# Reworked tail of the down projection: four-deep residual and output staging, queued evacuation of finished accumulators, and a new set of buffers for the final layer norm

A Trainium2 kernel in raw Bass for eight cores, reviewed for correctness before it was run.

## The reference

~~~python
import numpy as np
import jax
import jax.numpy as jnp
def _softmax(x, axis=-1):
    return jax.nn.softmax(x, axis=axis)
def _gelu(x):
    return jax.nn.gelu(x, approximate=True)
def _silu(x):
    return jax.nn.silu(x)
def _sigmoid(x):
    return jax.nn.sigmoid(x)
def _layernorm(x, axis=-1, eps=1e-5):
    m = jnp.mean(x, axis=axis, keepdims=True)
    v = jnp.var(x, axis=axis, keepdims=True)
    return (x - m) / jnp.sqrt(v + eps)
def _scatter_add(tgt, idx, src, axis=0):
    return tgt.at[idx].add(src)
def _segment_sum(src, seg, n):
    return jax.ops.segment_sum(src, seg, n)
kernel_name = 'mk_seq_postln_d1_jaxref_2048_66e469'
def setup_inputs(seed: int = 0):
    np.random.seed(seed)
    _w = jnp.asarray
    def _L0_attn_setup():
        import jax, jax.numpy as jnp
        import numpy as np
        B, S, E, H, G = (2, 2048, 2048, 16, 4)
        D = E // H
        key = jax.random.key(seed)
        ks = jax.random.split(key, 7)
        scale = 1.0 / np.sqrt(E)
        x = jax.random.normal(ks[0], (B, S, E), dtype=jnp.float32)
        Wq = jax.random.normal(ks[1], (H, E, D), dtype=jnp.float32) * scale
        bq = jax.random.normal(ks[2], (H, D), dtype=jnp.float32) * 0.02
        Wk = jax.random.normal(ks[3], (G, E, D), dtype=jnp.float32) * scale
        bk = jax.random.normal(ks[4], (G, D), dtype=jnp.float32) * 0.02
        Wv = jax.random.normal(ks[5], (G, E, D), dtype=jnp.float32) * scale
        bv = jax.random.normal(ks[6], (G, D), dtype=jnp.float32) * 0.02
        return {'x': x, 'Wq': Wq, 'bq': bq, 'Wk': Wk, 'bk': bk, 'Wv': Wv, 'bv': bv}
    _L0_attn_in = _L0_attn_setup()
    def _L0_ffn_setup():
        import jax, jax.numpy as jnp
        import numpy as np
        HIDDEN = 2048
        INTER = 8192
        SCALE = 64.0
        def fwht(x):
            orig_shape = x.shape
            n = orig_shape[-1]
            x = x.reshape(-1, n)
            h = 1
            while h < n:
                x = x.reshape(-1, n // (2 * h), 2, h)
                a, b = (x[:, :, 0, :], x[:, :, 1, :])
                x = jnp.stack([a + b, a - b], axis=2).reshape(-1, n)
                h *= 2
            return (x / jnp.sqrt(jnp.asarray(n, x.dtype))).reshape(orig_shape)
        key = jax.random.key(seed)
        ks = jax.random.split(key, 8)
        inp = jax.random.normal(ks[0], (4, 2048, HIDDEN), dtype=jnp.float32)
        SU_ug = jnp.where(jax.random.bernoulli(ks[1], 0.5, (HIDDEN,)), 1.0, -1.0).astype(jnp.float32)
        SU_dp = jnp.where(jax.random.bernoulli(ks[2], 0.5, (INTER,)), 1.0, -1.0).astype(jnp.float32)
        Wscale_ug = jax.random.uniform(ks[3], (2 * INTER,), jnp.float32, 0.5, 1.5)
        Wscale_dp = jax.random.uniform(ks[4], (HIDDEN,), jnp.float32, 0.5, 1.5)
        W_up = jax.random.normal(ks[5], (INTER, HIDDEN), dtype=jnp.float32) * 0.02
        W_gate = jax.random.normal(ks[6], (INTER, HIDDEN), dtype=jnp.float32) * 0.02
        W_down = jax.random.normal(ks[7], (HIDDEN, INTER), dtype=jnp.float32) * 0.02
        return {'input': inp, 'SU_ug': SU_ug, 'SU_dp': SU_dp, 'Wscale_ug': Wscale_ug, 'Wscale_dp': Wscale_dp, 'W_up': W_up, 'W_gate': W_gate, 'W_down': W_down}
    _L0_ffn_in = _L0_ffn_setup()
    _d = {
        "L0_attn_x": _L0_attn_in["x"],
        "L0_attn_Wq": _L0_attn_in["Wq"],
        "L0_attn_bq": _L0_attn_in["bq"],
        "L0_attn_Wk": _L0_attn_in["Wk"],
        "L0_attn_bk": _L0_attn_in["bk"],
        "L0_attn_Wv": _L0_attn_in["Wv"],
        "L0_attn_bv": _L0_attn_in["bv"],
        "L0_ffn_SU_ug": _L0_ffn_in["SU_ug"],
        "L0_ffn_SU_dp": _L0_ffn_in["SU_dp"],
        "L0_ffn_Wscale_ug": _L0_ffn_in["Wscale_ug"],
        "L0_ffn_Wscale_dp": _L0_ffn_in["Wscale_dp"],
        "L0_ffn_W_up": _L0_ffn_in["W_up"],
        "L0_ffn_W_gate": _L0_ffn_in["W_gate"],
        "L0_ffn_W_down": _L0_ffn_in["W_down"],
    }
    _x0 = _d["L0_attn_x"]
    _d["L0_attn_x"] = jax.random.normal(jax.random.fold_in(jax.random.key(seed), 1), (2, 4096, 2048), dtype=_x0.dtype)
    del _x0
    return _d
def reference(L0_attn_x, L0_attn_Wq, L0_attn_bq, L0_attn_Wk, L0_attn_bk, L0_attn_Wv, L0_attn_bv, L0_ffn_SU_ug, L0_ffn_SU_dp, L0_ffn_Wscale_ug, L0_ffn_Wscale_dp, L0_ffn_W_up, L0_ffn_W_gate, L0_ffn_W_down):
    def _L0_attn_ref(x, Wq, bq, Wk, bk, Wv, bv):
        import jax, jax.numpy as jnp
        import numpy as np
        B, S, E, H, G = (2, 2048, 2048, 16, 4)
        D = E // H
        h, e, d = Wq.shape
        g = Wk.shape[0]
        per = h // g
        s = x.shape[1]
        q = jnp.einsum('bse,hed->bhsd', x, Wq) + bq[None, :, None, :]
        kg = jnp.einsum('bse,ged->bgsd', x, Wk) + bk[None, :, None, :]
        vg = jnp.einsum('bse,ged->bgsd', x, Wv) + bv[None, :, None, :]
        k = jnp.repeat(kg, per, axis=1)
        v = jnp.repeat(vg, per, axis=1)
        scores = jnp.einsum('bhqd,bhkd->bhqk', q, k) * (1.0 / np.sqrt(d))
        causal = jnp.triu(jnp.ones((s, s), dtype=bool), k=1)
        scores = jnp.where(causal[None, None, :, :], -jnp.inf, scores)
        attn = jax.nn.softmax(scores, axis=-1)
        out = jnp.einsum('bhqk,bhkd->bhqd', attn, v)
        return out.transpose(0, 2, 1, 3).reshape(x.shape[0], s, h * d)
    def _L0_ffn_ref(input, SU_ug, SU_dp, Wscale_ug, Wscale_dp, W_up, W_gate, W_down):
        import jax, jax.numpy as jnp
        import numpy as np
        HIDDEN = 2048
        INTER = 8192
        SCALE = 64.0
        def fwht(x):
            orig_shape = x.shape
            n = orig_shape[-1]
            x = x.reshape(-1, n)
            h = 1
            while h < n:
                x = x.reshape(-1, n // (2 * h), 2, h)
                a, b = (x[:, :, 0, :], x[:, :, 1, :])
                x = jnp.stack([a + b, a - b], axis=2).reshape(-1, n)
                h *= 2
            return (x / jnp.sqrt(jnp.asarray(n, x.dtype))).reshape(orig_shape)
        n = SU_ug.shape[0]
        x = input.reshape(-1, n)
        x = fwht(x * SU_ug) / SCALE
        x_up = x @ W_up.T * (Wscale_ug[:INTER] * SCALE)
        x_gate = x @ W_gate.T * (Wscale_ug[INTER:] * SCALE)
        x = jax.nn.silu(x_gate) * x_up
        x = fwht(x * SU_dp) / SCALE
        x = x @ W_down.T * (Wscale_dp * SCALE)
        return x.reshape(input.shape)
    x = L0_attn_x
    x = _layernorm(x + _L0_attn_ref(x, L0_attn_Wq, L0_attn_bq, L0_attn_Wk, L0_attn_bk, L0_attn_Wv, L0_attn_bv), axis=-1)
    x = _layernorm(x + _L0_ffn_ref(x, L0_ffn_SU_ug, L0_ffn_SU_dp, L0_ffn_Wscale_ug, L0_ffn_Wscale_dp, L0_ffn_W_up, L0_ffn_W_gate, L0_ffn_W_down), axis=-1)
    return x
~~~

## The kernel before

This version passed the check below.

Parts that the change does not touch are left out, as marked.

~~~python
import math
from collections import defaultdict, deque
from contextlib import ExitStack
import numpy as np
import concourse.bass as bass
import concourse.mybir as mybir
from concourse.bass_utils import run_bass_kernel_spmd
F32 = mybir.dt.float32
BF16 = mybir.dt.bfloat16
AF = mybir.ActivationFunctionType
ALU = mybir.AluOpType
B, S, E, H, G, D = 2, 4096, 2048, 16, 4, 128
INTER = 8192
T = 1024
HT = 512
KC = E // 128
IC = INTER // 128
NBLK = S // 512
NT = T // 128
VW = 130
CEXP = 30.0
EPS = 1e-5
INV_SQRT_D = 1.0 / math.sqrt(D)
C64R2 = 64.0 * math.sqrt(2.0)
K1 = 1024
O_KT = 0
O_V = 32 * K1
O_XS = O_V + 32 * 4 * VW * 2
O_WQ = O_XS + 48 * K1
O_HSU = O_WQ + 8 * K1
O_BV = O_HSU + 4 * K1
assert O_BV + 2 * K1 <= 128 * K1
O_XQ = 128 * K1
O_UN = 152 * K1
O_T2 = 160 * K1
ARENA = 192 * K1
O_E = O_XS
O_Q = O_E + 12 * K1
O_XR = O_Q + 6 * K1
O_HB = O_XR + 12 * K1
O_HT = O_HB + 2 * K1
O_F1 = O_HT + 2 * K1
O_NM = O_F1 + 4 * K1
O_DG = O_NM + 2 * K1
assert O_DG + 4 * K1 <= O_WQ
O_WD = [O_T2, O_T2 + 8 * K1, O_XQ, O_XQ + 8 * K1, O_XQ + 16 * K1, O_T2 + 16 * K1]
O_WROW = O_T2 + 24 * K1
O_HR = O_UN
O_H2 = O_UN + 4 * K1
CH_W = [256, 512, 512, 512, 256]
CH_E = [0, 256, 768, 1280, 1792]
CH_P = [0, 4, 12, 20, 28]
NPIECE = 32
def hadamard(n):
    h = np.array([[1.0]])
    while h.shape[0] < n:
        h = np.block([[h, h], [h, -h]])
    return h
class Prog:
# ... lines 60 to 62 left out
    def sem(self, *names):
        for name in names:
            self.h[name] = self.stack.enter_context(self.nc.semaphore(name))
# ... lines 66 to 79 left out
def build_nc():
    nc = bass.Bass("TRN2", target_bir_lowering=False)
    def din(name, shape):
        return nc.dram_tensor(name, shape, F32, kind="ExternalInput")
    xkv = din("xkv", [NBLK, 128, KC * 512])
    xq = din("xq", [KC, 128, T])
    xtok = din("xtok", [H, 128, T])
    WqT = din("WqT", [H, 128, KC * 128])
    WkT = din("WkT", [128, KC * 512])
    WvT = din("WvT", [128, KC * 512])
    bq_col = din("bq_col", [128, H])
    bk_col = din("bk_col", [128, G])
    bv_row = din("bv_row", [128, G * D])
    WupT = din("WupT", [IC, 128, KC * 128])
    WgateT = din("WgateT", [IC, 128, KC * 128])
    WdownP = din("WdownP", [NPIECE, 128, 4096])
    su_ug = din("su_ug", [128, KC])
    su_dp = din("su_dp", [128, IC])
    ws_up = din("ws_up", [128, IC])
    ws_gate = din("ws_gate", [128, IC])
    ws_dp = din("ws_dp", [128, E])
    mask_in = din("mask_in", [128, 128])
    h128_in = din("h128_in", [128, 128])
    st1_in = din("st1_in", [128, 128])
    st2_in = din("st2_in", [128, 128])
    ident_in = din("ident_in", [128, 128])
    out = nc.dram_tensor("out", [NT, 128, E], F32, kind="ExternalOutput")
    scr_h1 = nc.dram_tensor("scr_h1", [NT, 128, E], F32, kind="Internal")
    scr_h2 = nc.dram_tensor("scr_h2", [NT, 128, E], F32, kind="Internal")
    with ExitStack() as stack:
        e = stack.enter_context
        p = Prog(nc, stack)
        p.sem("pe", "dv", "ac", "pl", "cst", "cw", "xq")
        p.sem(*[f"xk{i}" for i in range(3)], *[f"x0{i}" for i in range(8)],
              *[f"x1{i}" for i in range(4)], *[f"wk{i}" for i in range(8)],
              *[f"wv{i}" for i in range(8)], "wq0", "wq1",
              *[f"xr{i}" for i in range(3)], *[f"hs{i}" for i in range(3)],
              *[f"f1{i}" for i in range(4)], *[f"ug{i}" for i in range(3)],
              *[f"b1{i}" for i in range(4)], *[f"wd{i}" for i in range(6)], "wrow",
              *[f"hr{i}" for i in range(3)], *[f"h2s{i}" for i in range(3)],
              *[f"fe{i}" for i in range(NT)], *[f"o{i}" for i in range(NT)])
        AR = e(nc.sbuf_tensor("AR", [128, ARENA // 2], BF16))
        PS = e(nc.psum_tensor("PS", [128, 4096], F32))
        def vb(off, n):
            return AR[:, off // 2: off // 2 + n]
        def vf(off, n):
            return AR[:, off // 2: off // 2 + 2 * n].bitcast(F32)
        def bank(b, lo=0, hi=512):
            return PS[:, b * 512 + lo: b * 512 + hi]
        def sb(name, n, dt=F32):
            return e(nc.sbuf_tensor(name, [128, n], dt))
        maskb, h128, st1, st2, ident = (sb(n, 128, BF16) for n in (
            "maskb", "h128", "st1", "st2", "ident"))
        ones_f = sb("ones_f", 128)
        a_b = sb("a_b", T)
        stat = sb("stat", NT * H * 6)
        mv = sb("mv", NT * 2)
        a_col, lncol = sb("a_col", NT), sb("lncol", NT)
        rcp = sb("rcp", 4)
        mv2, r2, nmr2 = sb("mv2", NT * 2), sb("r2", NT), sb("nmr2", NT)
        wmt = sb("wmt", KC * 128, BF16)
        bqc, bkc = sb("bqc", H), sb("bkc", G)
        suug, sudp = sb("suug", KC), sb("sudp", IC)
        wsup, wsgt = sb("wsup", IC), sb("wsgt", IC)
        scombo, sgate = sb("scombo", IC), sb("sgate", IC)
        hs_sc = sb("hs_sc", KC)
        negc, epsc = sb("negc", 1), sb("epsc", 1)
        sy, gp, pe, dv, ac = nc.sync, nc.gpsimd, nc.tensor, nc.vector, nc.scalar
        def mm(o, lhsT, rhs, start, stop):
            return pe.matmul(o, lhsT, rhs, start=start, stop=stop, skip_group_check=True)
        KT = [vb(O_KT + g * 8 * K1, S) for g in range(G)]
        V = [vb(O_V + t * 4 * VW * 2, 4 * VW) for t in range(S // 128)]
        vall = vb(O_V, (S // 128) * 4 * VW)
        xs = [vb(O_XS + i * 16 * K1, KC * 512) for i in range(3)]
        wk_sb, wv_sb = vb(O_T2, KC * 512), vb(O_T2 + 16 * K1, KC * 512)
        bvr = vf(O_BV, G * D)
        xqb = vb(O_XQ, KC * T)
        wq_sb = [vb(O_WQ + i * 4 * K1, KC * 128) for i in range(2)]
        hsu = [vb(O_HSU + c * 256, 128) for c in range(KC)]
        wm = [wmt[:, j * 128:(j + 1) * 128] for j in range(KC)]
        eb = [vb(O_E + i * 2 * K1, 1024) for i in range(6)]
        Qs = [vb(O_Q + i * 2 * K1, T) for i in range(3)]
        xr = [vf(O_XR + i * 4 * K1, T) for i in range(3)]
        hb = [vb(O_HB + i * K1, HT) for i in range(2)]
        hT = [vb(O_HT + i * K1, HT) for i in range(2)]
        f1s = [vb(O_F1 + i * K1, HT) for i in range(4)]
        nmb = vb(O_NM, T)
        dg = [vf(O_DG + i * 2 * K1, HT) for i in range(2)]
        t2 = [vb(O_T2 + h * 16 * K1, KC * HT) for h in range(2)]
        bt = [vb(h * 64 * K1, IC * HT) for h in range(2)]
        wup = [vb(O_XQ + i * 8 * K1, KC * 128) for i in range(3)]
        wgt = [vb(O_XQ + i * 8 * K1 + 4 * K1, KC * 128) for i in range(3)]
        gsl = [vb(O_UN + i * K1, HT) for i in range(2)]
        av = [vb(O_UN + 2 * K1 + i * K1, HT) for i in range(2)]
        b1 = [vb(O_UN + 4 * K1 + i * K1, HT) for i in range(4)]
        for dst, src in [(bkc[:, :], bk_col), (bvr, bv_row), (bqc[:, :], bq_col),
                         (suug[:, :], su_ug), (sudp[:, :], su_dp), (wsup[:, :], ws_up),
                         (wsgt[:, :], ws_gate)]:
            cst = p.inc(sy.dma_start(dst, src[:, :]), "cst", 16)
        def piece(dst, src, q, parts, name):
            n = KC * 512 // parts
            return p.inc(gp.dma_start(dst[:, q * n:(q + 1) * n], src[:, q * n:(q + 1) * n]),
                         f"{name}{q}", 16)
        x_tok = [None] * NBLK
        x0, x1, wkt, wvt = [], [], [], []
        for q in range(8):
            x0.append(piece(xs[0], xkv[0], q, 8, "x0"))
            wkt.append(piece(wk_sb, WkT, q, 8, "wk"))
            wvt.append(piece(wv_sb, WvT, q, 8, "wv"))
        for q in range(4):
            x1.append(piece(xs[1], xkv[1], q, 4, "x1"))
        def x_load(b, free):
            p.w(gp, free)
            x_tok[b] = p.inc(gp.dma_start(xs[b % 3], xkv[b][:, :]), f"xk{b % 3}", 16)
        x_load(2, None)
        for dst, src in [(maskb, mask_in), (h128, h128_in), (st1, st1_in), (st2, st2_in),
                         (ident, ident_in)]:
            cw = p.inc(gp.dma_start(dst[:, :], src[:, :]), "cw", 16)
        dv.memset(ones_f[:, :], 1.0)
        dv.memset(negc[:, :], -CEXP)
        p.inc(dv.memset(epsc[:, :], EPS), "dv")
        vones = p.inc(dv.memset(vall.rearrange("p (n c) -> p n c", c=VW)[:, :, D:D + 1], 1.0),
                      "dv")
        supad = a_b[:, 0:512].bitcast(BF16)
        z0 = p.inc(dv.memset(supad, 0.0), "dv")
        made = {}
        def small_constants():
            p.w(dv, cst)
            p.inc(dv.tensor_scalar(sgate[:, :], wsgt[:, :], C64R2, None, ALU.mult), "dv")
            t = p.inc(dv.tensor_scalar(scombo[:, :], wsup[:, :], C64R2 * C64R2, None,
                                       ALU.mult), "dv")
            p.w(dv, t, z0)
            p.inc(dv.tensor_tensor(scombo[:, :], scombo[:, :], sudp[:, :], ALU.mult), "dv")
            for h in range(8):
                made["sup"] = p.inc(dv.tensor_copy(
                    supad[:, h * 128 + h * 16: h * 128 + h * 16 + 16], suug[:, :]), "dv")
            p.w(dv, cw)
            for c in range(KC):
                made["hsu"] = p.inc(dv.tensor_scalar(hsu[c], h128[:, :], suug[:, c:c + 1], None,
                                                     ALU.mult), "dv")
        free = [None] * 8
        kv_n = [0]
        def evac_k(bk, tok, g, b):
            p.w(ac, cst, tok)
            free[bk] = p.inc(ac.activation(KT[g][:, b * 512:(b + 1) * 512], bank(bk),
                                           AF.Identity, bias=bkc[:, g:g + 1], scale=1.0), "ac")
        def evac_v(bk, tok, t_):
            p.w(dv, cst, tok)
            free[bk] = p.inc(dv.tensor_tensor(
                V[t_].rearrange("p (g c) -> p g c", c=VW)[:, :, 0:D],
                bank(bk).rearrange("p (g d) -> p g d", d=D),
                bvr.rearrange("p (g d) -> p g d", d=D), ALU.add), "dv")
        def k_mm(bk, g, x, kc):
            return mm(bank(bk), wk_sb[:, kc * 512 + g * 128: kc * 512 + (g + 1) * 128],
# ... lines 234 to 237 left out
        for b in range(NBLK):
            x = xs[b % 3]
            if b < 2:
# ... lines 241 to 243 left out
                for q in range(parts):
                    lo, hi = per * q, per * (q + 1)
                    p.w(pe, toks[q], *(wkt[lo // 2:(hi + 1) // 2]))
                    for g in range(4):
                        p.w(pe, free[g])
                        for kc in range(lo, hi):
                            last[g] = k_mm(g, g, x, kc)
                        if q == parts - 1:
                            evac_k(g, p.inc(last[g], "pe"), g, b)
                    p.w(pe, *(wvt[lo // 2:(hi + 1) // 2]))
                    for tt in range(4):
                        p.w(pe, free[4 + tt])
                        for kc in range(lo, hi):
                            last[tt] = v_mm(4 + tt, tt, x, kc)
                        if q == parts - 1:
                            ptok = p.inc(last[tt], "pe")
                            evac_v(4 + tt, ptok, b * 4 + tt)
            else:
                p.w(pe, x_tok[b])
                for g in range(4):
# ... lines 264 to 269 left out
                for tt in range(4):
# ... lines 271 to 273 left out
                    for kc in range(KC):
                        inst = v_mm(bk, tt, x, kc)
                    ptok = p.inc(inst, "pe")
                    evac_v(bk, ptok, b * 4 + tt)
            if b + 3 < NBLK:
                x_load(b + 3, ptok)
            if b == 2:
                small_constants()
# ... lines 282 to 284 left out
            if b == 4:
# ... lines 286 to 294 left out
                for j in range(KC):
                    wm_tok = p.inc(dv.tensor_scalar(wm[j], st1[:, :], hs_sc[:, j:j + 1], None,
                                                    ALU.mult), "dv")
        hsu_tok = made["hsu"]
        kv_done = ptok
        kv_ac, kv_dv = ("ac", p.n["ac"]), ("dv", p.n["dv"])
        wq_tok, wq_free = [None] * H, [None, None]
# ... lines 302 to 305 left out
        def q_mm(bk, h, hf, kc):
            if kc == 0:
                p.w(pe, xq_tok, wq_tok[h], free[bk])
            return mm(bank(bk), wq_sb[h % 2][:, kc * 128:(kc + 1) * 128],
                      xqb[:, kc * T + hf * HT: kc * T + hf * HT + HT], kc == 0, kc == KC - 1)
        def q_evac(bk, h, hf, tok):
            p.w(dv, tok, cst)
            free[bk] = q_tok[h][hf] = p.inc(dv.tensor_scalar(
                Qs[h % 3][:, hf * HT:(hf + 1) * HT], bank(bk), bqc[:, h:h + 1], None,
                ALU.add), "dv")
            if hf == 1:
                wq_free[h % 2] = tok
# ... lines 318 to 320 left out
        def xr_load(h):
            p.w(sy, kv_done)
            if h >= 3:
                p.w(sy, *xr_free[h - 3])
            xr_tok[h] = p.inc(sy.dma_start(xr[h % 3], xtok[h][:, :]), f"xr{h % 3}", 16)
        for h in range(3):
            xr_load(h)
# ... lines 328 to 335 left out
        for n, (h, hf) in enumerate(halves):
            np_ = 8 if hf == 0 else 16
            for P in range(np_):
                r = P - 8 * hf
                steps.append((n, h, hf, P, r, max(0, 64 * r), P == 0, P == np_ - 1))
        NS = len(steps)
        LO = 3
# ... lines 343 to 346 left out
        due = defaultdict(list)
        items, fast = deque(), deque()
        h1_half, hb_tok, hT_tok = {}, {}, {}
        state = {"cur": None, "budget": 0.0, "n": 0}
        mask2 = maskb[:, :].rearrange("p (k j) -> p k j", k=2)
        o_off = [0, 256, 512, 768]
        def emit_S(i):
# ... lines 354 to 357 left out
            if i >= 2:
                p.w(pe, e_tok[i - 2][0])
            else:
                p.w(pe, kv_ac, kv_dv)
            for k2 in range(2):
# ... lines 363 to 454 left out
        def norm_cols(hf):
# ... lines 456 to 468 left out
            for q in range(4):
                state["dgm", hf] = p.inc(dv.tensor_scalar(
                    dg[0][:, q * 128:(q + 1) * 128], ident[:, :],
                    mv[:, 8 * hf + 2 * q: 8 * hf + 2 * q + 1], -1.0, ALU.mult, ALU.mult), "dv")
            p.w(dv, state["acol", hf], state.get("dg1"))
            for q in range(4):
                state["dga", hf] = p.inc(dv.tensor_scalar(
                    dg[1][:, q * 128:(q + 1) * 128], ident[:, :],
                    a_col[:, 4 * hf + q:4 * hf + q + 1], None, ALU.mult), "dv")
        def row_mm(hf, which, bk):
            p.w(pe, state[("dgm", "dga")[which], hf], free[bk])
            return mm(bank(bk), ones_f[:, :], dg[which], True, True)
        def row_mean(hf, bk, tok):
            state["dg0"] = tok
            p.w(dv, tok)
            free[bk] = state["nm", hf] = p.inc(dv.tensor_copy(
                nmb[:, hf * HT:(hf + 1) * HT], bank(bk)), "dv")
        def row_scale(hf, bk, tok):
            state["dg1"] = tok
            p.w(dv, tok, hs_pe)
            free[bk] = state["a", hf] = p.inc(dv.tensor_copy(
                a_b[:, hf * HT:(hf + 1) * HT], bank(bk)), "dv")
        t2_tok = [[None] * KC for _ in range(2)]
        def st1_mm(hf, j, bk):
            p.w(pe, f1_tok[2 * hf], f1_tok[2 * hf + 1], state["nm", hf], wm_tok, free[bk])
            mm(bank(bk), st1[:, :], t2[hf][:, j * HT:(j + 1) * HT], True, False)
            return mm(bank(bk), wm[j], nmb[:, hf * HT:(hf + 1) * HT], False, True)
        def st1_evac(hf, j, bk, tok):
            p.w(dv, tok, state["a", hf])
            free[bk] = t2_tok[hf][j] = p.inc(dv.tensor_tensor(
                t2[hf][:, j * HT:(j + 1) * HT], bank(bk), a_b[:, hf * HT:(hf + 1) * HT],
                ALU.mult), "dv")
        def add_item(ready, cost, mms, done, first=False):
            (fast if first else items).append((ready, cost, mms, done))
        def q_item(h, hf, ready):
            add_item(ready, 1.0, [lambda bk, kc=kc: q_mm(bk, h, hf, kc) for kc in range(KC)],
                     lambda bk, tok: q_done(bk, h, hf, tok))
        def q_done(bk, h, hf, tok):
            q_evac(bk, h, hf, tok)
            if hf == 1 and h + 2 < H:
                wq_load(h + 2)
            if hf == 1 and h == H - 1:
                for c in range(3):
                    ug_load(c)
        def run_items(i, quota):
            state["i"] = i
            state["budget"] = min(state["budget"] + quota, 4.0)
            while state["budget"] >= 1.0:
                if state["cur"] is None:
                    line = next((x for x in (fast, items) if x and x[0][0] <= i), None)
                    if line is None:
                        return
                    state["cur"] = [line.popleft(), 0, 6 + state["n"] % 2]
                    state["n"] += 1
                (ready, cost, mms, done), k, bk = state["cur"]
                inst = mms[k](bk)
                state["budget"] -= cost
                if k + 1 == len(mms):
                    state["cur"] = None
                    done(bk, p.inc(inst, "pe"))
                else:
                    state["cur"][1] += 1
        first_step = {}
        for i, s_ in enumerate(steps):
            first_step.setdefault((s_[1], s_[2]), i)
        for h in range(1, H):
            for hf in range(2):
                q_item(h, hf, first_step[(max(h - 2, 0), 0)])
        ug_tok, ug_free = [None] * IC, [None] * 3
        def ug_load(c):
            p.w(gp, ug_free[c % 3], ("pe", p.n["pe"]) if c < 3 else None)
            p.inc(gp.dma_start(wup[c % 3], WupT[c][:, :]), f"ug{c % 3}", 16)
            ug_tok[c] = p.inc(gp.dma_start(wgt[c % 3], WgateT[c][:, :]), f"ug{c % 3}", 16)
# ... lines 542 to 552 left out
        def norm_A():
# ... lines 554 to 558 left out
            for j in range(KC):
                add_item(lastA + 12 + j // 2, 2.0, [lambda bk, j=j: st1_mm(0, j, bk)],
                         lambda bk, t_, j=j: st1_evac(0, j, bk, t_))
        due[lastA + LO + 4].append(norm_A)
        for i in range(NS + LO):
            if i < NS:
# ... lines 565 to 577 left out
            if i < NS:
                emit_mask(i)
        while items or fast or state["cur"]:
            run_items(10 ** 9, 4.0)
        assert not due
# ... lines 583 to 592 left out
        b1_tok = [None] * 4
        pend = deque()
        seen = defaultdict(int)
        nB = len(halves) - 1
        insert = defaultdict(list)
        def one(bk, f_mms, f_done):
            for f_mm in f_mms:
                inst = f_mm(bk)
            f_done(bk, p.inc(inst, "pe"))
        insert[(0, 8)].append(lambda: one(
            6, [lambda bk, q=q: tr_mm(nB, q, bk) for q in range(4)],
            lambda bk, t_: (tr_evac(nB, bk, t_), norm_cols(1))))
        insert[(0, 16)].append(lambda: one(7, [lambda bk: f1_mm(nB, 15, bk)],
                                           lambda bk, t_: f1_evac(nB, 15, 1, bk, t_)))
        insert[(1, 0)].append(lambda: one(6, [lambda bk: row_mm(1, 0, bk)],
                                          lambda bk, t_: row_mean(1, bk, t_)))
        insert[(1, 4)].append(lambda: one(7, [lambda bk: row_mm(1, 1, bk)],
                                          lambda bk, t_: row_scale(1, bk, t_)))
        for j in range(KC):
            k = 16 + 4 * j
            insert[(1 + min(k // 32, 1), k % 32 if k < 64 else 31)].append(
                lambda j=j: one(6 + j % 2, [lambda bk: st1_mm(1, j, bk)],
                                lambda bk, t_: st1_evac(1, j, bk, t_)))
        def stage1(u, c, hf, tok):
# ... lines 617 to 620 left out
            av_free[k] = t_
            s_ = 2 * hf + c % 2
            p.w(dv, t_, b1_free[s_])
            free[bk] = t_ = p.inc(dv.tensor_copy(b1[s_], bank(bk)), "dv")
            p.w(sy, t_)
            if u < 4:
                p.w(sy, att_pe, *xr_free[15], *xr_free[14], *xr_free[13])
            for g in range(2):
                b1_free[s_] = b1_tok[s_] = p.inc(sy.dma_start(
                    bt[hf][g * 64 + c: g * 64 + c + 1, :].rearrange("a (j t) -> a j t", j=IC),
                    b1[s_][g * 64:(g + 1) * 64, :]), f"b1{s_}", 16)
        wd_tok, wd_free = [None] * NPIECE, [None] * NPIECE
        wd = [vb(O_WD[k % 6], 4096) for k in range(NPIECE)]
        def wd_load(k, *toks):
            p.w(gp, *toks, wd_free[k - 6] if k >= 6 else None)
            wd_tok[k] = p.inc(gp.dma_start(wd[k], WdownP[k][:, :]), f"wd{k % 6}", 16)
        for u, (c, hf) in enumerate(order):
# ... lines 638 to 640 left out
            for kc in range(KC):
# ... lines 642 to 645 left out
                inst = mm(bank(k), wup[r][:, kc * 128:(kc + 1) * 128],
                          t2[hf][:, kc * HT:(kc + 1) * HT], kc == 0, kc == KC - 1)
            up_tok = p.inc(inst, "pe")
            if pend:
                stage1(*pend.popleft())
            p.w(pe, free[2 + k])
            for kc in range(KC):
                for fn in insert.pop((u, 16 + kc), []):
                    fn()
                inst = mm(bank(2 + k), wgt[r][:, kc * 128:(kc + 1) * 128],
                          t2[hf][:, kc * HT:(kc + 1) * HT], kc == 0, kc == KC - 1)
            gt = p.inc(inst, "pe")
            seen[c] += 1
            if seen[c] == 2:
                ug_free[r] = gt
                if c + 3 < IC:
                    ug_load(c + 3)
            if (c, hf) == (IC - 1, 0):
                t2A_done = gt
            p.w(ac, gt, gsl_free[k])
            at = p.inc(ac.activation(gsl[k], bank(2 + k), AF.Silu, bias=0.0,
                                     scale=sgate[:, c:c + 1]), "ac")
            free[2 + k] = at
            p.w(dv, at, up_tok, av_free[k])
            t_ = p.inc(dv.scalar_tensor_tensor(av[k], bank(k), scombo[:, c:c + 1], gsl[k],
                                               ALU.mult, ALU.mult), "dv")
            free[k] = gsl_free[k] = t_
            pend.append((u, c, hf, t_))
            if u == len(order) - 2:
                wd_load(0, t2A_done)
                wd_load(1, t2A_done)
        stage1(*pend.popleft())
        assert not insert
        ffn_pe = gt
        for k in range(2, 6):
            wd_load(k, ffn_pe)
        end_ffn = [("dv", p.n["dv"]), ("pe", p.n["pe"]), ("ac", p.n["ac"]), *b1_tok]
        wrow = vf(O_WROW, E)
        p.w(sy, ffn_pe)
        wrow_tok = p.inc(sy.dma_start(wrow, ws_dp[:, :]), "wrow", 16)
        hr = [vf(O_HR, HT), vf(O_HR + 2 * K1, HT), a_b[:, 0:HT]]
        h2 = [vf(O_H2, HT), vf(O_H2 + 2 * K1, HT), a_b[:, HT:T]]
        outs = [(c, t) for c in range(5) for t in range(NT)]
        hr_tok, hr_free, h2_free = [None] * len(outs), [None] * 3, [[], [], []]
        acc_free = list(free)
        def hr_load(k):
            c, t = outs[k]
            p.w(sy, *(end_ffn if k < 3 else []), hr_free[k % 3],
                *[(f"hs{i}", p.n[f"hs{i}"]) for i in range(3)])
            hr_tok[k] = p.inc(sy.dma_start(
                hr[k % 3][:, 0:CH_W[c]], scr_h1[t][:, CH_E[c]:CH_E[c] + CH_W[c]]),
                f"hr{k % 3}", 16)
        for k in range(3):
            hr_load(k)
        def bts(hf, j, lo=0, hi=HT):
            return bt[hf][:, j * HT + lo: j * HT + hi]
        n2 = [0]
        def second(hf, j):
            bk = 4 + n2[0] % 4
            n2[0] += 1
            p.w(pe, b1_tok[2 * hf], b1_tok[2 * hf + 1], acc_free[bk])
            t_ = p.inc(mm(bank(bk), st2[:, :], bts(hf, j), True, True), "pe")
            if n2[0] % 2:
                p.w(dv, t_)
                acc_free[bk] = p.inc(dv.tensor_copy(bts(hf, j), bank(bk)), "dv")
            else:
                p.w(ac, t_)
                acc_free[bk] = p.inc(ac.copy(bts(hf, j), bank(bk)), "ac")
            return acc_free[bk]
        def wd_part(c, f):
            w = CH_W[c]
            k = CH_P[c] + f * w // 4096
            lo = f * w % 4096
            return k, wd[k][:, lo:lo + w]
        def acc_of(c, t):
            if c == 0:
                return t // 2, 256 * (t % 2)
            if c == 4:
                return 4 + t % 4, 0
            return (t + 4) % 8, 0
        def down_mm(c, t, f):
            bk, lo = acc_of(c, t)
            k, wpart = wd_part(c, f)
            p.w(pe, wd_tok[k])
            if f == 0:
                p.w(pe, acc_free[bk])
            return mm(bank(bk, lo, lo + CH_W[c]), bts(t // 4, f, (t % 4) * 128,
                                                      (t % 4 + 1) * 128), wpart,
                      f == 0 and lo == 0, f == IC - 1)
        st_pieces = 8
        def h2_stats(t, c, tile, tok):
            p.w(dv, tok)
            for i in range(CH_W[c] // 256):
                o_ = (t * st_pieces + CH_E[c] // 256 + i) * 6
                t_ = p.inc(dv.bn_stats(stat[:, o_:o_ + 6], tile[:, i * 256:(i + 1) * 256]), "dv")
            return t_
        def h2_make(k, dst, tok):
            c, t = outs[k]
            w = CH_W[c]
            bk, lo = acc_of(c, t)
            p.w(dv, tok, wrow_tok)
            t_ = p.inc(dv.tensor_tensor(dst, bank(bk, lo, lo + w), wrow[:, CH_E[c]:CH_E[c] + w],
                                        ALU.mult), "dv")
            acc_free[bk] = t_
            p.w(dv, t_, hr_tok[k])
            t_ = p.inc(dv.scalar_tensor_tensor(dst, hr[k % 3][:, 0:w], a_col[:, t:t + 1], dst,
                                               ALU.mult, ALU.add), "dv")
            hr_free[k % 3] = t_
            if k + 3 < len(outs):
                hr_load(k + 3)
            return t_
        def down_out(k, tok):
            c, t = outs[k]
            dst = h2[k % 3][:, 0:CH_W[c]]
            p.w(dv, *h2_free[k % 3])
            t_ = h2_make(k, dst, tok)
            p.w(sy, t_)
            st = p.inc(sy.dma_start(scr_h2[t][:, CH_E[c]:CH_E[c] + CH_W[c]], dst),
                       f"h2s{k % 3}", 16)
            h2_free[k % 3] = [st, h2_stats(t, c, dst, t_)]
        LAG2, SKEW = 3, 16
        ev = [[None] * IC, [None] * IC]
        pieces_loaded = 6
        def group(c, g, f):
            nonlocal pieces_loaded
            if c == 0:
                p.w(pe, ev[g][f])
            for t in range(4 * g, 4 * g + 4):
                inst = down_mm(c, t, f)
                if f == IC - 1 and (c > 0 or t % 2):
                    ptok = p.inc(inst, "pe")
                    for t_ in ((t,), (t - 1, t))[c == 0]:
                        down_out(NT * c + t_, ptok)
            k, _ = wd_part(c, f)
            if g == 1 and (f + 1) * CH_W[c] % 4096 == 0:
                wd_free[k] = ptok if f == IC - 1 else p.inc(inst, "pe")
                if k + 6 < NPIECE:
                    wd_load(k + 6)
        for c in range(4):
            lag = LAG2 if c == 0 else 0
            for i in range(IC + SKEW + lag):
                if c == 0:
                    for hf in range(2):
                        if 0 <= i - SKEW * hf < IC:
                            ev[hf][i - SKEW * hf] = second(hf, i - SKEW * hf)
                for g in range(2):
                    f = i - lag - SKEW * g
                    if 0 <= f < IC:
                        group(c, g, f)
        stores = [(f"h2s{i}", p.n[f"h2s{i}"]) for i in range(3)]
        fb = [vf(O_WD[2], E), vf(O_WD[3], E), vf(O_WD[2], E), vf(O_WD[3], E),
              *[vf(i * 8 * K1, E) for i in range(4)]]
        fe_tok, o_tok2 = [None] * NT, [None] * NT
        fb_ready = [wd_free[26], wd_free[27]] + [None] * 6
        W3 = CH_E[4]
        def fetch(t):
            p.w(sy, fb_ready[t], *stores)
            fe_tok[t] = p.inc(sy.dma_start(fb[t][:, 0:W3], scr_h2[t][:, 0:W3]), f"fe{t}", 16)
        def final(t, tok):
            F = fb[t]
            p.w(dv, fb_ready[t])
            h2t = h2_make(NT * 4 + t, F[:, W3:E], tok)
            s_ = h2_stats(t, 4, F[:, W3:E], h2t)
            p.w(dv, s_)
            o_ = t * st_pieces * 6
            t_ = p.inc(dv.bn_aggr(mv2[:, 2 * t:2 * t + 2], stat[:, o_:o_ + st_pieces * 6]), "dv")
            p.w(ac, t_)
            l_ = p.inc(ac.activation(r2[:, t:t + 1], mv2[:, 2 * t + 1:2 * t + 2], AF.Ln,
                                     bias=epsc[:, 0:1], scale=1.0), "ac")
            p.w(ac, l_)
            r_ = p.inc(ac.activation(r2[:, t:t + 1], r2[:, t:t + 1], AF.Exp, scale=-0.5), "ac")
            p.w(dv, r_)
            n_ = p.inc(dv.scalar_tensor_tensor(nmr2[:, t:t + 1], mv2[:, 2 * t:2 * t + 1], -1.0,
                                               r2[:, t:t + 1], ALU.mult, ALU.mult), "dv")
            p.w(ac, n_, fe_tok[t], h2t)
            lo = p.inc(ac.activation(F[:, 0:896], F[:, 0:896], AF.Identity,
                                     bias=nmr2[:, t:t + 1], scale=r2[:, t:t + 1]), "ac")
            p.w(dv, n_, fe_tok[t])
            hi = p.inc(dv.tensor_scalar(F[:, 896:E], F[:, 896:E], r2[:, t:t + 1],
                                        nmr2[:, t:t + 1], ALU.mult, ALU.add), "dv")
            p.w(sy, hi)
            p.inc(sy.dma_start(out[t][:, 896:E], F[:, 896:E]), f"o{t}", 16)
            p.w(sy, lo)
            o_tok2[t] = p.inc(sy.dma_start(out[t][:, 0:896], F[:, 0:896]), f"o{t}", 16)
        fetch(0)
        fetch(1)
        for t in range(NT):
            for f in range(IC):
                inst = down_mm(4, t, f)
            tok = p.inc(inst, "pe")
            if t == 3:
                for q in range(4, NT):
                    fb_ready[q] = tok
                    fetch(q)
            final(t, tok)
            if t + 2 < 4:
                fb_ready[t + 2] = o_tok2[t]
                fetch(t + 2)
        p.w(sy, *o_tok2)
    return nc
def _prep_host(inputs):
    x = np.ascontiguousarray(np.asarray(inputs["L0_attn_x"]), dtype=np.float32)
    Wq = np.asarray(inputs["L0_attn_Wq"], np.float32)
    bq = np.asarray(inputs["L0_attn_bq"], np.float32)
    Wk = np.asarray(inputs["L0_attn_Wk"], np.float32)
    bk = np.asarray(inputs["L0_attn_bk"], np.float32)
    Wv = np.asarray(inputs["L0_attn_Wv"], np.float32)
    bv = np.asarray(inputs["L0_attn_bv"], np.float32)
    su_ug = np.asarray(inputs["L0_ffn_SU_ug"], np.float32)
    su_dp = np.asarray(inputs["L0_ffn_SU_dp"], np.float32)
    ws_ug = np.asarray(inputs["L0_ffn_Wscale_ug"], np.float32)
    ws_dp = np.asarray(inputs["L0_ffn_Wscale_dp"], np.float32)
    W_up = np.asarray(inputs["L0_ffn_W_up"], np.float32)
    W_gate = np.asarray(inputs["L0_ffn_W_gate"], np.float32)
    W_down = np.asarray(inputs["L0_ffn_W_down"], np.float32)
    xT = np.ascontiguousarray(x.transpose(0, 2, 1))
    WqT = np.ascontiguousarray(
        Wq.transpose(1, 0, 2).reshape(E, H * D)
        .reshape(16, 128, 16, 128).transpose(2, 1, 0, 3).reshape(H, 128, KC * 128))
    def kv_rows(w):
        return np.ascontiguousarray(
            w.transpose(1, 0, 2).reshape(KC, 128, G * D).transpose(1, 0, 2)
            .reshape(128, KC * G * D))
    def ug_rows(w):
        return np.ascontiguousarray(
            w.T.reshape(16, 8, 16, INTER).transpose(2, 1, 0, 3).reshape(E, INTER)
            .reshape(16, 128, 64, 128).transpose(2, 1, 0, 3).reshape(IC, 128, KC * 128))
    wd = W_down.T.reshape(64, 2, 64, E).transpose(2, 1, 0, 3).reshape(IC, 128, E)
    WdownP = np.ascontiguousarray(np.concatenate([
        wd[:, :, e0:e0 + w].reshape(IC * w // 4096, 4096 // w, 128, w).transpose(0, 2, 1, 3)
        .reshape(IC * w // 4096, 128, 4096) for e0, w in zip(CH_E, CH_W)]))
    def cols(v, n):
        return np.ascontiguousarray(v.reshape(n, 128).T)
# ... lines 879 to 894 left out
    for core in range(8):
# ... lines 896 to 901 left out
        m.update(xkv=xkv[b], mask_in=mask,
                 xq=np.ascontiguousarray(xT[b][:, c::4].reshape(KC, 128, T)),
                 xtok=np.ascontiguousarray(
                     x[b][c::4].reshape(NT, 128, H, D).transpose(2, 1, 0, 3)
                     .reshape(H, 128, T)))
        in_maps.append(m)
    return in_maps
def _assemble(results):
# ... lines 910 to 914 left out
def kernel(**inputs):
    in_maps = _prep_host(inputs)
    nc = build_nc()
    res = run_bass_kernel_spmd(nc, in_maps, core_ids=list(range(8)))
    return _assemble(res.results)
~~~

## The change

The change aims to keep the tensor engine running at the end of each down-projection chunk by queuing finished accumulators in `late` and evacuating one at a time between later matmul groups. Residual loads and `h2` staging go from three slots to four, with `h2` moved into `a_b` and `wmt`, which are idle after the FFN. The residual pieces for the last chunk are prefetched into eight small `hr4` tiles. Four row buffers for the final layer norm are fetched before chunk 4 begins, and the last 256 columns of `wrow` are copied to `wr4` so that the `wrow` space can serve as one of them.

~~~diff
--- before.py
+++ after.py
@@ -115,9 +115,10 @@
               *[f"wv{i}" for i in range(8)], "wq0", "wq1",
               *[f"xr{i}" for i in range(3)], *[f"hs{i}" for i in range(3)],
               *[f"f1{i}" for i in range(4)], *[f"ug{i}" for i in range(3)],
               *[f"b1{i}" for i in range(4)], *[f"wd{i}" for i in range(6)], "wrow",
-              *[f"hr{i}" for i in range(3)], *[f"h2s{i}" for i in range(3)],
+              *[f"hr{i}" for i in range(4)], *[f"h2s{i}" for i in range(4)],
+              *[f"hq{i}" for i in range(NT)],
               *[f"fe{i}" for i in range(NT)], *[f"o{i}" for i in range(NT)])
         AR = e(nc.sbuf_tensor("AR", [128, ARENA // 2], BF16))
         PS = e(nc.psum_tensor("PS", [128, 4096], F32))
         def vb(off, n):
@@ -137,8 +138,9 @@
         a_col, lncol = sb("a_col", NT), sb("lncol", NT)
         rcp = sb("rcp", 4)
         mv2, r2, nmr2 = sb("mv2", NT * 2), sb("r2", NT), sb("nmr2", NT)
         wmt = sb("wmt", KC * 128, BF16)
+        wr4 = sb("wr4", CH_W[4])
         bqc, bkc = sb("bqc", H), sb("bkc", G)
         suug, sudp = sb("suug", KC), sb("sudp", IC)
         wsup, wsgt = sb("wsup", IC), sb("wsgt", IC)
         scombo, sgate = sb("scombo", IC), sb("sgate", IC)
@@ -682,21 +684,23 @@
         end_ffn = [("dv", p.n["dv"]), ("pe", p.n["pe"]), ("ac", p.n["ac"]), *b1_tok]
         wrow = vf(O_WROW, E)
         p.w(sy, ffn_pe)
         wrow_tok = p.inc(sy.dma_start(wrow, ws_dp[:, :]), "wrow", 16)
-        hr = [vf(O_HR, HT), vf(O_HR + 2 * K1, HT), a_b[:, 0:HT]]
-        h2 = [vf(O_H2, HT), vf(O_H2 + 2 * K1, HT), a_b[:, HT:T]]
+        wmf = wmt[:, :].bitcast(F32)
+        hr = [vf(O_UN + i * 2 * K1, HT) for i in range(4)]
+        hr4 = [vf(O_UN + t * K1, CH_W[4]) for t in range(NT)]
+        h2 = [a_b[:, 0:HT], a_b[:, HT:T], wmf[:, 0:HT], wmf[:, HT:T]]
         outs = [(c, t) for c in range(5) for t in range(NT)]
-        hr_tok, hr_free, h2_free = [None] * len(outs), [None] * 3, [[], [], []]
+        hr_tok, hr_free, h2_free = [None] * len(outs), [None] * 4, [[], [], [], []]
         acc_free = list(free)
         def hr_load(k):
             c, t = outs[k]
-            p.w(sy, *(end_ffn if k < 3 else []), hr_free[k % 3],
+            dst, name = (hr[k % 4][:, 0:CH_W[c]], f"hr{k % 4}") if c < 4 else (hr4[t], f"hq{t}")
+            p.w(sy, *(end_ffn if k < 4 else []), hr_free[k % 4 if c < 4 else t // 2],
                 *[(f"hs{i}", p.n[f"hs{i}"]) for i in range(3)])
-            hr_tok[k] = p.inc(sy.dma_start(
-                hr[k % 3][:, 0:CH_W[c]], scr_h1[t][:, CH_E[c]:CH_E[c] + CH_W[c]]),
-                f"hr{k % 3}", 16)
-        for k in range(3):
+            hr_tok[k] = p.inc(sy.dma_start(dst, scr_h1[t][:, CH_E[c]:CH_E[c] + CH_W[c]]),
+                              name, 16)
+        for k in range(4):
             hr_load(k)
         def bts(hf, j, lo=0, hi=HT):
             return bt[hf][:, j * HT + lo: j * HT + hi]
         n2 = [0]
@@ -743,40 +747,41 @@
             c, t = outs[k]
             w = CH_W[c]
             bk, lo = acc_of(c, t)
             p.w(dv, tok, wrow_tok)
-            t_ = p.inc(dv.tensor_tensor(dst, bank(bk, lo, lo + w), wrow[:, CH_E[c]:CH_E[c] + w],
-                                        ALU.mult), "dv")
+            row = wrow[:, CH_E[c]:CH_E[c] + w] if c < 4 else wr4[:, :]
+            t_ = p.inc(dv.tensor_tensor(dst, bank(bk, lo, lo + w), row, ALU.mult), "dv")
             acc_free[bk] = t_
             p.w(dv, t_, hr_tok[k])
-            t_ = p.inc(dv.scalar_tensor_tensor(dst, hr[k % 3][:, 0:w], a_col[:, t:t + 1], dst,
+            res = hr[k % 4][:, 0:w] if c < 4 else hr4[t]
+            t_ = p.inc(dv.scalar_tensor_tensor(dst, res, a_col[:, t:t + 1], dst,
                                                ALU.mult, ALU.add), "dv")
-            hr_free[k % 3] = t_
-            if k + 3 < len(outs):
-                hr_load(k + 3)
+            if c < 4:
+                hr_free[k % 4] = t_
+            if k + 4 < 4 * NT:
+                hr_load(k + 4)
             return t_
         def down_out(k, tok):
             c, t = outs[k]
-            dst = h2[k % 3][:, 0:CH_W[c]]
-            p.w(dv, *h2_free[k % 3])
+            dst = h2[k % 4][:, 0:CH_W[c]]
+            p.w(dv, *h2_free[k % 4])
             t_ = h2_make(k, dst, tok)
             p.w(sy, t_)
             st = p.inc(sy.dma_start(scr_h2[t][:, CH_E[c]:CH_E[c] + CH_W[c]], dst),
-                       f"h2s{k % 3}", 16)
-            h2_free[k % 3] = [st, h2_stats(t, c, dst, t_)]
+                       f"h2s{k % 4}", 16)
+            h2_free[k % 4] = [st, h2_stats(t, c, dst, t_)]
         LAG2, SKEW = 3, 16
         ev = [[None] * IC, [None] * IC]
-        pieces_loaded = 6
+        late = deque()
         def group(c, g, f):
-            nonlocal pieces_loaded
             if c == 0:
                 p.w(pe, ev[g][f])
             for t in range(4 * g, 4 * g + 4):
                 inst = down_mm(c, t, f)
                 if f == IC - 1 and (c > 0 or t % 2):
                     ptok = p.inc(inst, "pe")
                     for t_ in ((t,), (t - 1, t))[c == 0]:
-                        down_out(NT * c + t_, ptok)
+                        late.append((NT * c + t_, ptok))
             k, _ = wd_part(c, f)
             if g == 1 and (f + 1) * CH_W[c] % 4096 == 0:
                 wd_free[k] = ptok if f == IC - 1 else p.inc(inst, "pe")
                 if k + 6 < NPIECE:
@@ -791,22 +796,31 @@
                 for g in range(2):
                     f = i - lag - SKEW * g
                     if 0 <= f < IC:
                         group(c, g, f)
-        stores = [(f"h2s{i}", p.n[f"h2s{i}"]) for i in range(3)]
-        fb = [vf(O_WD[2], E), vf(O_WD[3], E), vf(O_WD[2], E), vf(O_WD[3], E),
-              *[vf(i * 8 * K1, E) for i in range(4)]]
+                if late and (c > 0 or i % 3 == 0):
+                    down_out(*late.popleft())
+        while late:
+            down_out(*late.popleft())
+        for t in range(NT):
+            hr_load(4 * NT + t)
+        stores = [(f"h2s{i}", p.n[f"h2s{i}"]) for i in range(4)]
+        fb = [(vf(o_, T), vf(o_ + 4 * K1, T)) for o_ in (O_WD[2], O_WD[3], O_WROW)] + \
+            [(a_b[:, :], wmf)]
+        fb += [fb[0], fb[1], fb[2], (vf(0, T), vf(4 * K1, T))]
         fe_tok, o_tok2 = [None] * NT, [None] * NT
-        fb_ready = [wd_free[26], wd_free[27]] + [None] * 6
         W3 = CH_E[4]
-        def fetch(t):
-            p.w(sy, fb_ready[t], *stores)
-            fe_tok[t] = p.inc(sy.dma_start(fb[t][:, 0:W3], scr_h2[t][:, 0:W3]), f"fe{t}", 16)
-        def final(t, tok):
-            F = fb[t]
-            p.w(dv, fb_ready[t])
-            h2t = h2_make(NT * 4 + t, F[:, W3:E], tok)
-            s_ = h2_stats(t, 4, F[:, W3:E], h2t)
+        def fetch(t, *ready):
+            p.w(sy, *ready, *stores)
+            p.inc(sy.dma_start(fb[t][0], scr_h2[t][:, 0:T]), f"fe{t}", 16)
+            fe_tok[t] = p.inc(sy.dma_start(fb[t][1][:, 0:W3 - T], scr_h2[t][:, T:W3]),
+                              f"fe{t}", 16)
+        def final(t, tok, *ready):
+            lo_, hi_ = fb[t]
+            new = hi_[:, W3 - T:]
+            p.w(dv, *ready)
+            h2t = h2_make(NT * 4 + t, new, tok)
+            s_ = h2_stats(t, 4, new, h2t)
             p.w(dv, s_)
             o_ = t * st_pieces * 6
             t_ = p.inc(dv.bn_aggr(mv2[:, 2 * t:2 * t + 2], stat[:, o_:o_ + st_pieces * 6]), "dv")
             p.w(ac, t_)
@@ -816,32 +830,36 @@
             r_ = p.inc(ac.activation(r2[:, t:t + 1], r2[:, t:t + 1], AF.Exp, scale=-0.5), "ac")
             p.w(dv, r_)
             n_ = p.inc(dv.scalar_tensor_tensor(nmr2[:, t:t + 1], mv2[:, 2 * t:2 * t + 1], -1.0,
                                                r2[:, t:t + 1], ALU.mult, ALU.mult), "dv")
-            p.w(ac, n_, fe_tok[t], h2t)
-            lo = p.inc(ac.activation(F[:, 0:896], F[:, 0:896], AF.Identity,
-                                     bias=nmr2[:, t:t + 1], scale=r2[:, t:t + 1]), "ac")
+            p.w(ac, n_, fe_tok[t])
+            lo = p.inc(ac.activation(lo_, lo_, AF.Identity, bias=nmr2[:, t:t + 1],
+                                     scale=r2[:, t:t + 1]), "ac")
             p.w(dv, n_, fe_tok[t])
-            hi = p.inc(dv.tensor_scalar(F[:, 896:E], F[:, 896:E], r2[:, t:t + 1],
-                                        nmr2[:, t:t + 1], ALU.mult, ALU.add), "dv")
+            hi = p.inc(dv.tensor_scalar(hi_, hi_, r2[:, t:t + 1], nmr2[:, t:t + 1], ALU.mult,
+                                        ALU.add), "dv")
             p.w(sy, hi)
-            p.inc(sy.dma_start(out[t][:, 896:E], F[:, 896:E]), f"o{t}", 16)
+            p.inc(sy.dma_start(out[t][:, T:E], hi_), f"o{t}", 16)
             p.w(sy, lo)
-            o_tok2[t] = p.inc(sy.dma_start(out[t][:, 0:896], F[:, 0:896]), f"o{t}", 16)
-        fetch(0)
-        fetch(1)
+            o_tok2[t] = p.inc(sy.dma_start(out[t][:, 0:T], lo_), f"o{t}", 16)
+        p.w(dv, wrow_tok)
+        row_end = p.inc(dv.tensor_copy(wr4[:, :], wrow[:, W3:E]), "dv")
+        p.w(dv, row_end)
+        ready = [wd_free[26], wd_free[27], row_end, None, None, None, None, None]
+        for t in range(4):
+            fetch(t, ready[t])
         for t in range(NT):
             for f in range(IC):
                 inst = down_mm(4, t, f)
             tok = p.inc(inst, "pe")
             if t == 3:
-                for q in range(4, NT):
-                    fb_ready[q] = tok
-                    fetch(q)
-            final(t, tok)
-            if t + 2 < 4:
-                fb_ready[t + 2] = o_tok2[t]
-                fetch(t + 2)
+                fetch(7, tok)
+                ready[7] = tok
+            p.w(dv, *stores) if t == 3 else None
+            final(t, tok, ready[t])
+            if t < 3:
+                ready[t + 4] = o_tok2[t]
+                fetch(t + 4, o_tok2[t])
         p.w(sy, *o_tok2)
     return nc
 def _prep_host(inputs):
     x = np.ascontiguousarray(np.asarray(inputs["L0_attn_x"]), dtype=np.float32)
~~~

## The check

The check is the build for the chip, then a run in the instruction-level simulator with its race detector on. The run must end, and the outputs must be finite and agree with the reference within bounds. The ways it can end:

A. it passes
B. a data race: two accesses to the same memory (SBUF, PSUM or DRAM) that nothing orders, a PSUM bank conflict among them
C. a semaphore race: a wait that different increments can meet, or an increment or clear that is not ordered with a wait and can change what the wait sees
D. deadlock or hang: instructions wait on each other for ever, whether the build finds the cycle, the simulator stops, or the run times out
E. NaN or inf turns up in an output or on the way
F. wrong values: finite, but they differ from the reference by more than the check allows
G. a read of memory that was never written or still holds another tile's data, or an access out of bounds
H. the build refuses the kernel: no space, an operand or instruction that the hardware rules do not allow, or a check of the builder such as low-precision accumulation
I. the chip stops the program with an error

## The review, before the run

**Deferred evacuation against PSUM reuse (least trusted).** `down_mm` waits on `acc_free[bk]` as it stands when the matmul is traced. An evacuation still in `late` at that moment would leave a stale token and let PE overwrite the bank.
- Chunk 0, group 0 ends at i=66, and k=0..3 are popped at 66, 69, 72 and 75. Group 1 ends at i=82, and 82 % 3 is 1, so k=4..7 carry over.
- Chunk 1 starts on banks 4..7, whose tokens come from `second`, all traced by i=79. It pops k=4..7 at i=0..3. Banks 0..3 are first written at i=16, after those pops.
- In chunks 1 to 3, group 0 ends at i=63 and its banks 4..7 are popped at i=63..66. Group 1 ends at i=79; one item is popped there and three carry over.
- The next chunk opens on banks 4..7 and pops the three at i=0..2. It touches banks 0..3 only at i=16.
- The `while late` drain precedes chunk 4. There t=4..7 reuse banks 4..7 after `final(t-4)` has set `acc_free`.
- In chunk 0 two tiles share a bank. Both are queued with the odd tile's `ptok`, so DVE never reads a half still being accumulated.

**Residual slots.** `hr[i]` covers 152K–160K, formerly `gsl`, `av` and `b1`.
- Loads k<4 wait `end_ffn`, which includes `*b1_tok`. Later loads wait `hr_free[k % 4]`, set just before `hr_load(k + 4)`.
- The guard `k + 4 < 4 * NT` stops at k=31. The eight chunk-4 loads follow the drain.
- `hr4[t]` lies inside `hr[t // 2]` and waits that slot's final reader. Each `hq{t}` has one increment of 16.

**`h2` in `a_b` and `wmt`.** The earlier readers are `st1_evac` and `st1_mm`. The first DVE write waits a down-projection PE token, which follows both through `t2_tok`. Reuse waits the slot's store and its statistics through `h2_free`. Each `h2s{i}` gets eight serialised stores, 128 in all.

**Final buffers.**
- `fb[0]` and `fb[1]` are the slots of pieces 26 and 27, fetched after `wd_free[26]` and `wd_free[27]`. Pieces 28..31 use slots 4, 5, 0 and 1.
- `fb[2]` is `wrow`, fetched after `row_end`, which follows every earlier DVE read of `wrow`. DVE waits `row_end` before reading `wr4`.
- `fb[3]` is `a_b` plus `wmt`, with `ready[3]` None. The fetch waits all `stores`. The `bn_stats` reads are covered because the same queue already waited `row_end` for `fetch(2, ...)`.
- The DVE write to its last 256 columns is covered by `p.w(dv, *stores) if t == 3 else None`.
- `fb[4..6]` wait `o_tok2[t]`, the second of two increments on `o{t}`, so the value is 32 and covers both output DMAs.
- `fb[7]` is bytes 0–8K, `bt[0]` for j=0..7. It waits the PE token of t=3; later tiles read `bt[1]`.

**Fetch semaphores.** Each `fe{t}` receives two DMAs, and readers wait only for the total of 32.

**Coverage and shapes.** The fetch fills 1024 + 768 columns, and `new = hi_[:, W3 - T:]` supplies the remaining 256. Statistics piece 7 is written before `bn_aggr`. ACT handles only `lo_`, so dropping `h2t` from its wait is safe.

**Deadlock.** Every wait names an increment already traced, so program order is a valid execution order. The in-order sync queue adds no cycle.

**Space.** The arena is 196608 bytes per partition. The named tensors bring the sum to about 212456, including 1024 for `wr4`. The Trainium skill's SBUF page gives 224 KiB less 16 KiB of descriptor scratch, which is about 208 KiB. The margin of a few hundred bytes survives 32- or 64-byte rounding but is narrow. Semaphores number 96.

**Numerics.** The arithmetic is the same; only the column split between ACT and DVE moves from 896 to 1024.

Chances: A 0.88, B 0.04, C 0.01, D 0.01, E 0.01, F 0.01, G 0.01, H 0.03, I 0.00.

Forecast: A

## The result

The version passed the check. It also gave the right result on a Trainium2 chip.

## An earlier try

An earlier version of this change failed with a data race:

~~~text
RaceCondition: Single-core race (core 0)
READ(wr4) without proper synchronization with prior op WRITE(wr4) which is DVE instruction #1414, but this READ is only synchronized with DVE instructions through #1411.
Prior Instruction I-17663 : DVE TensorCopy out=[dt.float32@wr4_set:[[256, 128], [1, 256]]] in=[dt.float32@AR_set+48896:[[49152, 128], [1, 256]]]  update:S[dv]++1
Current Instruction I-17749 : DVE TensorTensor out=[dt.float32@AR_set+34560:[[49152, 128], [1, 256]]] in=[dt.float32@PS_set+2048:[[4096, 128], [1, 256]], dt.float32@wr4_set:[[256, 128], [1, 256]]] op=AluOpType.mult  update:S[dv]++1
~~~

From that version to this one:

~~~diff
--- before.py
+++ after.py
@@ -837,18 +837,19 @@
             p.w(dv, n_, fe_tok[t])
             hi = p.inc(dv.tensor_scalar(hi_, hi_, r2[:, t:t + 1], nmr2[:, t:t + 1], ALU.mult,
                                         ALU.add), "dv")
             p.w(sy, hi)
             p.inc(sy.dma_start(out[t][:, T:E], hi_), f"o{t}", 16)
             p.w(sy, lo)
             o_tok2[t] = p.inc(sy.dma_start(out[t][:, 0:T], lo_), f"o{t}", 16)
         p.w(dv, wrow_tok)
         row_end = p.inc(dv.tensor_copy(wr4[:, :], wrow[:, W3:E]), "dv")
+        p.w(dv, row_end)
         ready = [wd_free[26], wd_free[27], row_end, None, None, None, None, None]
         for t in range(4):
             fetch(t, ready[t])
         for t in range(NT):
             for f in range(IC):
                 inst = down_mm(4, t, f)
             tok = p.inc(inst, "pe")
             if t == 3:
                 fetch(7, tok)
~~~

## Which parts matter

Each of these was run through the same check:

- the change without its part at lines 693 to 755 (from `p.w(sy, *(end_ffn if k < 3 else []), hr_free[k % 3],`) of the kernel before: failed with a data race ("RaceCondition: Single-core race (core 0) / WRITE(AR) without proper synchronization with prior op WRITE(AR) that updates hr2 to 176, but this WRITE only waited on hr2 >= 160. Both are SDMA packets (numbered per (queue, engine) ring, over the whole run, in the order their producers registered them): prior is packets on HWDGE queue of SP (qSPDynamicHW) engines 0,1,2,3,4,5,6,7,8,9,10,11,12,13,14,15 (#405 on engine 0); current is packets on HWDGE queue of SP (qSPDynamicHW) engines 0,1,2,3,4,5,6,7,8,9,10,11,12,13,14,15 (#411 on engine 0): same ring (engine 0)")

## Why

The new `wr4` copy is decided by the earlier try. `row_end = p.inc(dv.tensor_copy(wr4[:, :], wrow[:, W3:E]), "dv")` writes `wr4`, and the first DVE instruction of `final(0)` reads it. The output address in the report, 34560 floats, is byte 135K. That is `fb[0][1]` plus 768 floats, an address that t=0 and t=4 share; by t=4 DVE has waited DVE counts later than the copy, so the read is t=0's.

In the earlier try nothing made DVE wait for its own copy before that read: ahead of it `final(0)` waited `ready[0]`, `tok` and `wrow_tok`, none of which is a DVE count. The report says the read is only synchronised through #1411 while the copy is #1414. That count fits the multiply-add of k=31, then its two `bn_stats` (512/256), then the copy. The added line `p.w(dv, row_end)` closes it. Listing `row_end` in `ready[2]` alone came too late for t=0; t=1 was covered, since `final(0)` makes DVE wait for DVE counts later than the copy.

The residual loads are decided in part by the run without lines 693 to 755. There `h2_make` kept the old guard `if k + 3 < len(outs)`, so k=29 already issued the load of k=32. The new loop `hr_load(4 * NT + t)` then issued k=32 a second time. On `hr2` the loads are k=2, 5, ..., 32, so k=29 brings it to 160 and k=32 to 176. For that slot the second load waited for the reader of k=29 and for nothing later, as in "only waited on hr2 >= 160". This reading is by count and fits both numbers. In the full version `if k + 4 < 4 * NT` stops prefetching at k=31, and each chunk-4 tile is loaded once, on its own `hq{t}`.

The other places rest on the code and the passing run; no slip in them was run:

- **Deferred evacuation.** `late.append((NT * c + t_, ptok))` delays the update of `acc_free`, so a bank must be popped before its next `down_mm` with f=0 is traced. At the end of chunk 0, k=4..7 are still queued and hold banks 2 and 3. Chunk 1 opens on banks 4..7, pops those four at i=0..3, and reaches banks 0..3 only at i=16. Chunks 1 to 3 carry three items over, popped at i=0..2 or by the `while late` drain. A much smaller `SKEW`, or sparser popping, could let PE wait on a stale token.
- **`hr4` over `hr`.** Tile `hr4[t]` lies in slot `t // 2`, and the load waits `hr_free[k % 4 if c < 4 else t // 2]`, that slot's last reader.
- **`fb[3]` over `h2`.** `fetch` waits `*stores`. The sync queue has also waited `row_end` for `fetch(2, ...)`, and that count follows the last `bn_stats`. Fetching tile 3 before tile 2 would lose that cover. The DVE write to its last 256 columns must follow the store of k=31, which reads those columns; `p.w(dv, *stores) if t == 3 else None` states that order, though DVE's earlier wait on `fe_tok[0]`, whose fetch waited `*stores`, already implies it.
- **`fb[2]` over `wrow`.** The fetch waits `row_end`, and chunk 4 reads `wr4` instead.
- **`fb[4..6]` and `fb[7]`.** The first wait `o_tok2[t]`, the second of two increments on `o{t}`. The last waits the PE token of t=3, after which `bt[0]` is not read.

The runs do not show which of these waits are needed rather than merely sufficient. They also do not show how close the SBUF allocation comes to its limit.

## On a chip

The simulator pass leaves timing on silicon open; here one chip run gave the right result, though a single run exercises only the orderings that happened in it. The earlier try's missing wait was not run on a chip: the Trainium skill's page "VectorE: DVE Perf Modes" reports stale same-engine reads without a semaphore in some cases, but nothing shown says whether this read, which also waits for 64 matmuls, would have been stale.

## The review in hindsight

The forecast was right. Two steps match what the runs showed to matter. "DVE waits `row_end` before reading `wr4`" is the wait whose absence failed the earlier try. "The guard `k + 4 < 4 * NT` stops at k=31. The eight chunk-4 loads follow the drain" is the condition that keeps k=32 from being loaded twice, which the run with lines 693 to 755 left out did.

The count of `late` pops against bank reuse was sound and carried the place it trusted least, although neither failing run touched it. One real weakness is weight: the `row_end` wait was given a single clause under the final buffers. It did not say that for t=0 the reader is the very next DVE instruction, or that no other wait of `final(0)` ahead of that read covers the copy. `ready[0]`, `tok` and `wrow_tok` would have shown this.

## What to carry to other kernels

When a copy is added so that its source can be reused, order it twice: the engine that overwrites the source must wait for it, and so must the first reader of the copy, even on the same engine. A token stored in a per-trip list does not protect the trips before the one that waits on it, so check trip 0. When a prefetch changes from chained to an explicit loop, count the loads of each index and make sure the old chain stops before the loop begins.
